# A change to a kernel

A Trainium2 kernel in Tile for eight cores. Each change is traced through the code before it is run; then its result is given, and at the end why.

## The inputs

The reference program's inputs, by name, type and shape, before any split over the cores:

~~~text
x: bfloat16 [4, 32, 32, 16]
L0_conv_M: bfloat16 [32, 32, 1, 32, 32, 1]
L0_conv_Wp: bfloat16 [32, 32, 1, 32, 32, 1]
L0_conv_G: bfloat16 [32, 32, 3, 3, 16, 16]
L1_conv_M: bfloat16 [32, 32, 1, 32, 32, 1]
L1_conv_Wp: bfloat16 [32, 32, 1, 32, 32, 1]
L1_conv_G: bfloat16 [32, 32, 3, 3, 16, 16]
L2_conv_M: bfloat16 [32, 32, 1, 32, 32, 1]
L2_conv_Wp: bfloat16 [32, 32, 1, 32, 32, 1]
L2_conv_G: bfloat16 [32, 32, 3, 3, 16, 16]
L3_conv_h0: bfloat16 [16, 16, 1, 1]
L3_conv_numerators: bfloat16 [4, 16, 16, 8, 8]
L3_conv_denumerator: bfloat16 [16, 16, 8, 8]
~~~

## The kernel

This version passes the check below.

~~~python
import numpy as np
import ml_dtypes
import concourse.bass as bass
import concourse.tile as tile
from concourse import mybir
BF = mybir.dt.bfloat16
F32 = mybir.dt.float32
ALU = mybir.AluOpType
AF = mybir.ActivationFunctionType
AX = mybir.AxisListType
ET = mybir.EngineType
EPS = 1e-5
CORES = ("core_a", "core_b", "hbm")
N_STAGES = 12
OFFS = (0, 1, 2, 3)
def input_shard_spec():
    spec = {}
    for l in range(3):
        spec[f"L{l}_conv_M"] = (CORES, None, None, None, None, None)
        spec[f"L{l}_conv_Wp"] = (CORES, None, None, None, None, None)
        spec[f"L{l}_conv_G"] = (CORES, None, None, None, None, None)
    spec["L3_conv_h0"] = (None, CORES, None, None)
    spec["L3_conv_numerators"] = (None, None, CORES, None, None)
    spec["L3_conv_denumerator"] = (None, CORES, None, None)
    return spec
def _tables():
    bf = ml_dtypes.bfloat16
    p = np.arange(128)
    t = {}
    t["ident"] = np.eye(128, dtype=np.float32).astype(bf)
    slot = np.where(p % 32 < 16, p % 32, 0)
    dm = (slot[:, None] == np.arange(16)[None, :]).astype(np.float32)
    jf = np.concatenate(
        [p[:, None] // 16 == np.arange(8)[None, :], -1.0 * (p[:, None] % 16 == np.arange(16)[None, :])],
        axis=1).astype(np.float32)
    tt, c = (p // 16) % 2, p % 16
    gm = np.zeros((128, 2, 2, 8), np.float32)
    gm[p, 0, tt, c // 2] = 1.0
    gm[p, 1, tt, c // 2] = -1.0
    t["pack"] = np.concatenate(
        [gm.reshape(128, 32), dm, jf, np.stack([tt, 1 - tt], axis=1)], axis=1).astype(np.float32)
    same = (c[:, None] // 2 == c[None, :] // 2)
    t["gsum"] = (same / 2048.0).astype(np.float32)
    neg = np.zeros((4, 16, 32, 16), np.float32)
    for k in range(16):
        neg[:, k, :, k] = -1.0
    t["negi"] = neg.reshape(4, 16, 512).astype(bf)
    t["neg1"] = np.broadcast_to(-np.eye(16, dtype=np.float32).reshape(1, 256), (128, 256)).astype(bf)
    k1, k2 = np.meshgrid(np.arange(32), np.arange(17), indexing="ij")
    k1, k2 = k1.ravel().astype(np.float64), k2.ravel().astype(np.float64)
    tw = np.zeros((65, 2, 640), np.float64)
    w0 = 2 * np.pi / 32
    for s in range(8):
        for u in range(8):
            ph = w0 * (k1 * (s + 1) + k2 * (u + 1))
            tw[s * 8 + u, 0, :544] = np.cos(ph)
            tw[s * 8 + u, 1, :544] = -np.sin(ph)
    for s, u in [(0, j) for j in range(9)] + [(j, 0) for j in range(1, 9)]:
        ph = w0 * (k1 * s + k2 * u)
        tw[64, 0, :544] += np.cos(ph)
        tw[64, 1, :544] += -np.sin(ph)
    tw[64, 0, 544:] = 1.0
    tw = tw.reshape(65, 1280)
    hi = tw.astype(bf)
    t["tw"] = np.stack([hi, (tw - hi.astype(np.float64)).astype(bf)], axis=1).reshape(65, 2560)
    wk = np.where((k2 == 0) | (k2 == 16), 1.0, 2.0) / 1024.0
    s, u = np.meshgrid(np.arange(32), np.arange(32), indexing="ij")
    s, u = s.ravel(), u.ravel()
    ph = w0 * (k1[:, None] * s[None, :] + k2[:, None] * u[None, :])
    ic = np.zeros((2, 640, 1024), np.float64)
    ic[0, :544] = wk[:, None] * np.cos(ph)
    ic[1, :544] = -wk[:, None] * np.sin(ph)
    t["ic"] = ic.reshape(2, 5, 128, 1024).transpose(2, 1, 0, 3).reshape(128, 10240).astype(np.float32).astype(bf)
    u4, v = p // 32, p % 32
    sh = np.zeros((128, 2, 4, 34), np.float32)
    sh[p, 0, u4, v + 1] = 1.0
    sh[p, 1, u4, v] = 1.0
    t["shift"] = sh.reshape(128, 272).astype(bf)
    sel = np.zeros((128, 8, 4, 4), np.float32)
    sel[p, v % 8, u4, v // 8] = 1.0
    t["sel"] = sel.reshape(128, 128).astype(bf)
    ri = np.zeros((8, 128, 4, 4, 32), np.float32)
    v8, i = p // 16, p % 16
    for r in range(8):
        for vb in range(4):
            for q in range(128):
                if i[q] // 2 == r:
                    ri[r, q, vb, i[q] % 2, vb * 8 + v8[q]] = 1.0
    t["ri"] = ri.reshape(8, 128, 512).astype(bf)
    return t
def kernel(tc, ins, outs):
    nc = tc.nc
    out = outs[0]
    tabs = {k: nc.inline_tensor(v, name=f"tab_{k}") for k, v in _tables().items()}
    hp = nc.dram_tensor("h_pad", [16, 2, 32, 64], BF)
    from contextlib import ExitStack
    with ExitStack() as es:
        ctx = es.enter_context
        cst = ctx(tc.sbuf_pool(name="cst", bufs=1))
        wk = ctx(tc.sbuf_pool(name="wk", bufs=2))
        dpool = ctx(tc.sbuf_pool(name="dpool", bufs=3))
        img = ctx(tc.sbuf_pool(name="img", bufs=2))
        psc = ctx(tc.psum_pool(name="psc", bufs=1))
        clk = {"pe": 0.0, "a": 0.0, "d": 0.0}
        freed = [0.0] * 8
        held = set()
        def bank(shape, dt, keep=None):
            i = min((i for i in range(8) if i not in held), key=lambda i: freed[i])
            if keep is not None:
                held.add(i)
                slot_of[keep] = i
            clk["pe"] = max(clk["pe"], freed[i])
            freed[i] = max(clk.values()) + 700
            slot_of["new"] = i
            return psc.tile(shape, dt, name=f"cv{i}")
        slot_of = {}
        def const(name, shape, dt, src, eng):
            tl = cst.tile(shape, dt, name=name)
            eng.dma_start(out=tl[:], in_=src)
            return tl
        X = [[cst.tile([128, 8, 16], BF, name=f"x_{l}_{b}") for b in range(4)] for l in range(3)]
        XO = [[cst.tile([128, 16], BF, name=f"xo_{l}_{b}") for b in range(4)] for l in range(3)]
        XT = [[cst.tile([128, 8, 136], BF, name=f"xt_{l}_{b}") if l or b else None for b in range(4)] for l in range(3)]
        RX = [cst.tile([128, 8, 16], BF, name=f"rx_{b}") for b in range(4)]
        YL = cst.tile([64, 8, 32], BF, name="yl")
        x = ins["x"]
        def load_x(b, eng):
            eng.dma_start(out=X[0][b][:], in_=x[b].rearrange("(k u) v c -> (u v) k c", u=4))
        G = [cst.tile([128, 5, 512], BF, name=f"g_{l}") for l in range(3)]
        taps = {0: (1, 2), 1: (4, 5), 2: (7, 8), 3: (0, 6), 4: (3, 9)}
        def load_g(l, r):
            src = ins[f"L{l}_conv_G"].rearrange("r j h w c f -> r (h w c) j f")
            def go(out, in_):
                nc.sync.dma_start(out=out, in_=in_)
            lo = 32 * r
            dst = G[l][lo:lo + 32].rearrange("p k (j f) -> p k j f", f=16)
            for k in range(3):
                go(dst[:, k], src[r, 48 * k:48 * k + 32])
            go(G[l][lo:lo + 16, 3, :], tabs["negi"][r])
            go(dst[16:32, 3], src[r, 80:96])
            go(dst[0:16, 4], src[r, 32:48])
            go(dst[16:32, 4], src[r, 128:144])
        ones = cst.tile([128, 128], BF, name="ones")
        nc.vector.memset(ones[:], 1.0 / 2048)
        eps = cst.tile([128, 1], F32, name="eps")
        nc.vector.memset(eps[:], EPS)
        warm = cst.tile([128, 1], F32, name="warm")
        load_x(0, nc.sync)
        ident = const("ident", [128, 128], BF, tabs["ident"][:, :], nc.scalar)
        gnat = cst.tile([128, 10, 16, 16], BF, name="gnat")
        nc.sync.dma_start(
            out=gnat[:, 1:10].rearrange("p t c f -> p (t c f)"), in_=ins["L0_conv_G"].rearrange("r j h w c f -> (r j) (h w c f)"))
        nc.scalar.activation(warm[:], eps[:], AF.Sqrt)
        apid = nc.scalar.partition_id()
        for b in (1, 2, 3, 0):
            nc.scalar.dma_start(
                out=XO[0][b][:], in_=x[b, bass.ds(apid * 4, 4)].rearrange("u v c -> (u v) c"))
        HS = {}
        HS["shift"] = const("shift", [128, 2, 136], BF, tabs["shift"][:, :].rearrange("p (h f) -> p h f", h=2), nc.scalar)
        pack = const("pack", [128, 74], F32, tabs["pack"][:, :], nc.sync)
        gmask = pack[:, 0:32].rearrange("p (a h g) -> p a h g", a=2, h=2)
        dmask, jf, edge = pack[:, 32:48], pack[:, 48:72], pack[:, 72:74]
        nc.sync.dma_start(out=gnat[:, 0].rearrange("p c f -> p (c f)"), in_=tabs["neg1"][:, :])
        load_x(1, nc.sync)
        WN, MN, WT, MT, RS = {}, {}, {}, {}, {}
        WB = {}
        def load_wb(l, r, g):
            if l not in WB:
                WB[l] = wk.tile([128, 4, 2, 1024], BF, name="wb")
            src = ins[f"L{l}_conv_Wp"].rearrange("i j a p q b -> i j (a p q b)")[r, 16 + 8 * g:24 + 8 * g]
            nc.sync.dma_start(out=WB[l][:, r, g, :], in_=src.unsqueeze(1).to_broadcast([8, 16, 1024]))
        for r in (0, 2, 1, 3):
            load_wb(0, r, 0)
        def load_wm(l, eng):
            MN[l] = wk.tile([128, 1024], BF, name="mnat")
            WN[l] = wk.tile([128, 1024], BF, name="wnat")
            eng.dma_start(out=MN[l][:], in_=ins[f"L{l}_conv_M"].rearrange("i j a p q b -> (i j) (a p q b)"))
            eng.dma_start(out=WN[l][:], in_=ins[f"L{l}_conv_Wp"].rearrange("i j a p q b -> (i j) (a p q b)"))
        load_x(2, nc.sync)
        for r in (0, 2, 1, 3):
            load_wb(0, r, 1)
        load_x(3, nc.sync)
        load_wm(0, nc.sync)
        pid = nc.sync.partition_id()
        XW2 = [cst.tile([128, 288], BF, name=f"xw_{i}") for i in range(4)]
        for i in (1, 2, 3, 0):
            nc.gpsimd.memset(XW2[i][:], 0.0)
        half = cst.tile([128, 8], F32, name="half")
        nc.gpsimd.memset(half[:], -0.5)
        one1 = cst.tile([128, 1], BF, name="one1")
        nc.gpsimd.memset(one1[:], 1.0)
        Q = [cst.tile([128, 34, 34], BF, name=f"q_{h}") for h in range(2)]
        for q in Q:
            nc.vector.memset(q[:], 0.0)
        A = [[cst.tile([128, 34, 32], BF, name=f"a_{i}_{w}") for w in range(2)] for i in range(2)]
        WZ = [cst.tile([128, 8, 4, 32], BF, name=f"wz_{i}") for i in range(2)]
        FZ = [cst.tile([128, 4, 96], F32, name=f"fz_{i}") for i in range(2)]
        def zeros_early():
            for z in A[1] + A[0][1:]:
                nc.gpsimd.memset(z[:, 0:34:33], 0.0)
        SP = {}
        AD, IMG, R, D, ACC, ST, XD, F = {}, {}, {}, {}, {}, {}, {}, {}
        def use(eng, ns):
            k = "a" if eng is nc.scalar else "d" if eng is nc.vector else None
            if k:
                clk[k] = max(clk[k], clk["pe"]) + ns
        XZ = []
        def zeros_late(n):
            if n == 0:
                for z in WZ + FZ:
                    nc.gpsimd.memset(z[:], 0.0)
                return
            for b in range(4):
                if not b:
                    HS["hs"] = cst.tile([128, 8, 64], BF, name="hs")
                    nc.gpsimd.memset(HS["hs"][:], 0.0)
                z = cst.tile([128, 240], BF, name=f"xz_{b}")
                nc.gpsimd.memset(z[:], 0.0)
                XZ.append(z)
        def gturn(k):
            dst = G[0][:, k].bitcast(F32).rearrange("p (j f) -> p f j", f=8)
            t0, t1 = taps[k]
            src = gnat[:].rearrange("p t c f -> p (t c f)").bitcast(F32).rearrange(
                "p (t c f) -> p f t c", c=16, f=8)[:, :, t0:t1 + 1:t1 - t0, :]
            nc.vector.transpose(dst, src)
        def warm_pe(n):
            junk = bank([128, 512], F32)
            for _ in range(n):
                nc.tensor.matmul(junk[:, 0:128], ones[:], ones[:], start=True, stop=True)
        def turn(l, which):
            nat = (MN if which == "m" else WN)[l]
            ps = bank([128, 8, 128], BF)
            for k in range(8):
                nc.tensor.transpose(ps[:, k, :], nat[:, 128 * k:128 * k + 128], ident[:])
            if which == "m":
                tl = wk.tile([128, 8, 128], BF, name="mt")
                MT[l] = tl
                nc.scalar.copy(tl[:], ps[:])
                use(nc.scalar, 1000)
                freed[slot_of["new"]] = clk["a"] + 100
            else:
                WT[l] = WZ[l % 2]
                nc.vector.tensor_copy(
                    WT[l][:, :, :, 0:16], ps[:].rearrange("p k (r j) -> p k r j", r=4)[:, :, :, 0:16])
                use(nc.vector, 400)
                freed[slot_of["new"]] = clk["d"] + 100
        def rowsum(l):
            ps = bank([128, 1], F32)
            for k in range(8):
                nc.tensor.matmul(ps[:], MT[l][:, k, :], one1[:], start=(k == 0), stop=(k == 7))
            RS[l] = wk.tile([128, 1], F32, name="rs")
            nc.scalar.copy(RS[l][:], ps[:])
        def square(l, b, eng):
            x2 = wk.tile([128, 128], BF, name="x2")
            xf = X[l][b][:].rearrange("p k c -> p (k c)")
            eng.tensor_tensor(out=x2[:], in0=xf, in1=xf, op=ALU.mult)
            ST[l, b] = [x2]
            use(eng, 400)
        def moments(l, b):
            x2 = ST[l, b][0]
            xf = X[l][b][:].rearrange("p k c -> p (k c)")
            ps = bank([128, 2, 128], F32)
            clk["pe"] += 300
            nc.tensor.matmul(ps[:, 0, :], ones[:], xf, start=True, stop=True)
            nc.tensor.matmul(ps[:, 1, :], ones[:], x2[:], start=True, stop=True)
            me = wk.tile([128, 2, 8], F32, name="me")
            nc.vector.tensor_reduce(
                out=me[:], in_=ps[:].rearrange("p q (k g e) -> p q g k e", k=8, g=8), axis=AX.XY, op=ALU.add)
            ST[l, b].append(me)
            use(nc.vector, 330)
            freed[slot_of["new"]] = clk["d"] + 100
        def variance(l, b, eng):
            me = ST[l, b][1]
            va = wk.tile([128, 8], F32, name="va")
            eng.tensor_tensor(out=va[:], in0=me[:, 0], in1=me[:, 0], op=ALU.mult)
            eng.tensor_tensor(out=va[:], in0=me[:, 1], in1=va[:], op=ALU.subtract)
            eng.tensor_scalar(out=va[:], in0=va[:], scalar1=0.0, scalar2=EPS, op0=ALU.max, op1=ALU.add)
            ST[l, b].append(va)
        def affine(l, b, eng):
            _, me, va = ST[l, b]
            ad = cst.tile([128, 2, 8], F32, name=f"ad_{l}_{b}")
            if eng is nc.vector:
                sq = wk.tile([128, 8], F32, name="sq")
                nc.scalar.activation(sq[:], va[:], AF.Sqrt)
                eng.reciprocal(ad[:, 0], sq[:])
            else:
                eng.tensor_tensor(out=ad[:, 0], in0=va[:], in1=half[:], op=ALU.pow)
            eng.tensor_tensor(out=ad[:, 1], in0=me[:, 0], in1=ad[:, 0], op=ALU.mult)
            AD[l, b] = ad
            pr = wk.tile([128, 2, 2, 8], F32, name="pr")
            eng.tensor_tensor(
                out=pr[:], in0=ad[:].unsqueeze(2).to_broadcast([128, 2, 2, 8]),
                in1=gmask, op=ALU.mult)
            ST[l, b].append(pr)
        def columns(l, b):
            pr = ST[l, b][3]
            sd = wk.tile([128, 4], F32, name="sd")
            if l or b:
                src, dst = pr[:].rearrange("p a h g -> p a (h g)"), sd[:, 0:2]
            else:
                src, dst = pr[:].rearrange("p a h g -> p (a h) g"), sd[:]
            nc.vector.tensor_reduce(out=dst, in_=src, axis=AX.X, op=ALU.add)
            ST[l, b].append(sd)
            use(nc.vector, 100)
        def widen(l, b, eng):
            xd = wk.tile([128, 8, 8, 16], BF, name="xd", bufs=1)
            eng.tensor_copy(xd[:], X[l][b][:].unsqueeze(2).to_broadcast([128, 8, 8, 16]))
            XD[l, b] = xd
            use(eng, 335)
        def planes(l, b, rows=((0, 32),)):
            sd = ST[l, b][4]
            pss = []
            for i in range(2):
                xd = XD[l, b]
                ps = bank([128, 32, 32], BF)
                for k in range(8):
                    nc.tensor.transpose(
                        ps[:, 4 * k:4 * k + 4, :].rearrange("p u v -> p (u v)"),
                        xd[:, k].rearrange("p a c -> p (a c)"), ident[:])
                pss.append(ps)
            mine = slot_of["new"]
            q0, q1 = Q
            clk["pe"] += 700
            IMG[l, b] = [None] * 3
            for lo, hi in rows:
                nc.vector.tensor_scalar(
                    out=q1[:, 1 + lo:1 + hi, 1:33], in0=pss[0][:, lo:hi], scalar1=sd[:, 1:2], scalar2=sd[:, 3:4],
                    op0=ALU.mult, op1=ALU.add)
                use(nc.vector, 720)
                nc.scalar.activation(
                    q0[:, 1 + lo:1 + hi, 1:33], pss[-1][:, lo:hi], AF.Identity, bias=sd[:, 2:3], scale=sd[:, 0:1])
                clk["a"] = max(clk["a"], clk["d"])
                use(nc.scalar, 1100)
                freed[mine] = clk["a"] + 100
                yield
        def plane_of(l, b):
            sd = ST[l, b][4]
            pair = A[b % 2]
            src = XT[l][b][:].rearrange("p r (u v) -> p (r u) v", v=34)
            nc.vector.tensor_scalar(
                out=pair[0][:, 1:33], in0=src[:, :, 0:32], scalar1=sd[:, 0:1], scalar2=sd[:, 1:2],
                op0=ALU.mult, op1=ALU.add)
            use(nc.vector, 600)
            nc.scalar.activation(
                pair[1][:, 1:33], src[:, :, 1:33], AF.Identity, bias=sd[:, 1:2], scale=sd[:, 0:1])
            use(nc.scalar, 1000)
            for w in range(2):
                side = pair[w][:, 1:33, 31 * w]
                nc.gpsimd.tensor_scalar(
                    out=side, in0=side, scalar1=edge[:, w:w + 1], scalar2=None, op0=ALU.mult)
            IMG[l, b] = pair + [None]
            down(l, b)
        def down(l, b):
            t = img.tile([128, 32, 32], BF, name="ib")
            src = A[b % 2][1]
            for r in range(4):
                for h in range(2):
                    lo = 32 * r + 16 * h
                    nc.sync.dma_start(
                        out=t[lo:lo + 16], in_=src[32 * r + 16:32 * r + 32, 2 * h:2 * h + 32])
            IMG[l, b][2] = t
        def taps_of(l, b, n, eng, lo=0, hi=34):
            q0, q1 = Q
            hi = min(hi, 32 if n else 34)
            IMG[l, b][0:2] = A[b % 2]
            if n == 0:
                t, in0, in1 = A[b % 2][0], q0[:, :, 0:32], q1[:, :, 1:33]
            elif n == 1:
                t, in0, in1 = A[b % 2][1][:, 1:33], q0[:, 1:33, 1:33], q1[:, 1:33, 2:34]
            else:
                if lo == 0:
                    IMG[l, b][2] = img.tile([128, 32, 32], BF, name="ib")
                t, in0, in1 = IMG[l, b][2], q0[:, 0:32, 2:34], q1[:, 2:34, 2:34]
            eng.tensor_tensor(out=t[:, lo:hi], in0=in0[:, lo:hi], in1=in1[:, lo:hi], op=ALU.add)
            use(eng, 20 * (hi - lo))
        def first(l, bs):
            n = len(bs)
            ps = bank([128, n, 16], F32)
            clk["pe"] += 200 * n
            for i, b in enumerate(bs):
                for k in range(8):
                    nc.tensor.matmul(ps[:, i], MT[l][:, k, :], X[l][b][:, k, :], start=(k == 0), stop=(k == 7))
            f = wk.tile([128, n, 8, 2], F32, name=f"f{n}", bufs=2)
            nc.scalar.copy(f[:].rearrange("p n g e -> p n (g e)"), ps[:])
            use(nc.scalar, 100)
            for i, b in enumerate(bs):
                F[l, b] = f[:, i]
        def first_end(l, b):
            f, ad = F[l, b], AD[l, b]
            sh = [128, 8, 2]
            nc.gpsimd.tensor_tensor(out=f, in0=f, in1=ad[:, 0].unsqueeze(2).to_broadcast(sh), op=ALU.mult)
            t = wk.tile([128, 8], F32, name="ft")
            nc.gpsimd.tensor_scalar(out=t[:], in0=ad[:, 1], scalar1=RS[l][:], scalar2=None, op0=ALU.mult)
            nc.gpsimd.tensor_tensor(out=f, in0=f, in1=t[:].unsqueeze(2).to_broadcast(sh), op=ALU.subtract)
            r = cst.tile([128, 16], F32, name=f"r_{l}_{b}")
            nc.gpsimd.tensor_tensor(out=r[:], in0=f.rearrange("p g e -> p (g e)"), in1=XO[l][b][:], op=ALU.add)
            R[l, b] = r
        def wpart(l, b, ks):
            if 0 in ks:
                ACC[l, b] = bank([128, 16, 16], F32, "acc")
            acc = ACC[l, b][:].rearrange("p j f -> p (j f)")
            for k in ks:
                if k == 7:
                    for g in range(2):
                        for r in range(4):
                            nc.tensor.matmul(
                                acc[32 * r:32 * r + 32, 0:16], FZ[b % 2][:, r, 32 * g:32 * g + 32], jf[:, 8:24],
                                start=False, stop=False, tile_position=(0, 32 * r))
                for r in range(4):
                    nc.tensor.matmul(
                        acc[32 * r:32 * r + 32, :], WT[l][:, k, r, :],
                        D[l, b, k // 4][:, r, 256 * (k % 4):256 * (k % 4) + 256],
                        start=(k == 0), stop=(k == 7), tile_position=(0, 32 * r))
            clk["pe"] += 131 * len(ks) + 330
        def fuse(l, b, eng):
            sp = SP[l, b]
            ss = wk.tile([128, 4, 2], F32, name="ss")
            eng.tensor_tensor(out=ss[:], in0=sp[:, :, :, 0], in1=sp[:, :, :, 1], op=ALU.add)
            fz = FZ[b % 2][:, :, 16:96].rearrange("p r (g s) -> p r g s", s=40)[:, :, :, 0:8]
            sh = [128, 4, 2, 8]
            eng.tensor_tensor(
                out=fz, in0=ss[:].unsqueeze(3).to_broadcast(sh),
                in1=jf[:, 0:8].unsqueeze(1).unsqueeze(1).to_broadcast(sh), op=ALU.mult)
        def wend(l, b, fast):
            acc = ACC[l, b]
            xn = XO[l + 1][b][:] if l < 2 else XZ[b][:, 112:128]
            pr = wk.tile([128, 16, 16], F32, name="prod")
            mask = dmask.unsqueeze(2).to_broadcast([128, 16, 16])
            if fast:
                nc.vector.tensor_tensor(out=pr[:], in0=acc[:], in1=mask, op=ALU.mult)
                sec = wk.tile([128, 16], F32, name="sec")
                nc.vector.tensor_reduce(out=sec[:], in_=pr[:].rearrange("p j f -> p f j"), axis=AX.X, op=ALU.add)
                nc.vector.tensor_tensor(out=xn, in0=R[l, b][:], in1=sec[:], op=ALU.subtract)
            else:
                nc.scalar.copy(pr[:], acc[:])
                use(nc.scalar, 290)
                tt = nc.gpsimd.tensor_tensor
                tt(out=pr[:], in0=pr[:], in1=mask, op=ALU.mult)
                for n in (8, 4, 2, 1):
                    tt(out=pr[:, 0:n], in0=pr[:, 0:n], in1=pr[:, n:2 * n], op=ALU.add)
                tt(out=xn, in0=R[l, b][:], in1=pr[:, 0], op=ALU.subtract)
            held.discard(slot_of["acc"])
            freed[slot_of["acc"]] = max(clk["pe"], clk["a"])
            if l < 2:
                share(X[l + 1][b], xn, sems[4 * l + b])
                widen_own(l + 1, b)
        def widen_own(l, b):
            nc.gpsimd.tensor_copy(
                XW2[b][:].rearrange("p (h q) -> p h q", h=2)[:, :, 0:128].rearrange(
                    "p h (r k) -> p h r k", k=32)[:, :, :, 0:16],
                XO[l][b][:].unsqueeze(1).unsqueeze(1).to_broadcast([128, 2, 4, 16]))
        def turn_own(l, b):
            ps = bank([128, 136], F32)
            for h in range(2):
                nc.tensor.matmul(ps[:], XW2[b][:, 128 * h:128 * h + 128], HS["shift"][:, h], start=(h == 0), stop=(h == 1))
            xt = wk.tile([128, 136], BF, name="xto")
            nc.scalar.copy(xt[:], ps[:])
            use(nc.scalar, 250)
            share(XT[l][b], xt[:], sems[13 + 4 * l + b])
        def share(dst, src, sem, pat="R p f -> S p R f"):
            inc = cc.remote_dma_broadcast_einops(dst[:], src, remote_sem=sem, repeat=pat)
            cc.wait_inc(sem, inc, acquire=[dst[:]])
        def filt_load():
            HS["tw"] = const("tw", [65, 2, 2, 640], BF, tabs["tw"][:, :].rearrange("p (h a f) -> p h a f", h=2, a=2), nc.sync)
            HS["ic"] = cst.tile([128, 5, 2, 1024], BF, name="big")
            HS["sel"] = const("sel", [128, 8, 16], BF, tabs["sel"][:, :].rearrange("p (a f) -> p a f", a=8), nc.sync)
            HS["gsum"] = const("gsum", [128, 128], F32, tabs["gsum"][:, :], nc.sync)
            HS["ri"] = const(
                "ri", [128, 4, 128], BF, tabs["ri"][bass.ds(pid, 1)].rearrange("o p (a f) -> p (o a) f", a=4), nc.sync)
            nat = cst.tile([64, 64], BF, name="tapnat")
            nc.sync.dma_start(out=nat[0:32], in_=ins["L3_conv_denumerator"].rearrange("i j s t -> (i j) (s t)"))
            nc.sync.dma_start(out=nat[32:64], in_=ins["L3_conv_numerators"][0].rearrange("i j s t -> (i j) (s t)"))
            h0 = cst.tile([32, 1], BF, name="h0")
            nc.sync.dma_start(out=h0[:], in_=ins["L3_conv_h0"].rearrange("i j a b -> (i j) (a b)"))
            HS["nat"], HS["h0"] = nat, h0
        def filt_ic(q):
            nc.sync.dma_start(
                out=HS["ic"][:, q].rearrange("p a f -> p (a f)"), in_=tabs["ic"][:, 2048 * q:2048 * q + 2048])
        def filt_spec():
            tp = cst.tile([65, 64], BF, name="taps")
            nc.gpsimd.memset(tp[64:65, 0:32], 1.0)
            nc.gpsimd.memset(tp[64:65, 32:64], 0.0)
            ps = bank([64, 64], BF)
            nc.tensor.transpose(ps[:], HS["nat"][:], ident[0:64, 0:64])
            nc.scalar.copy(tp[0:64, :], ps[:])
            HS["tp"] = tp
        def filt_freq():
            tp = HS["tp"]
            sp = cst.tile([128, 5, 2, 64], F32, name="spec")
            for lo, hi in ((0, 4), (4, 5)):
                ps = bank([128, hi - lo, 2, 64], F32)
                for q in range(lo, hi):
                    for a in range(2):
                        for h in range(2):
                            nc.tensor.matmul(ps[:, q - lo, a, :], HS["tw"][:, h, a, 128 * q:128 * q + 128], tp[:],
                                             start=(h == 0), stop=(h == 1))
                nc.scalar.copy(sp[:, lo:hi], ps[:])
            ar, br = sp[:, :, 0, 0:32], sp[:, :, 0, 32:64]
            ai, bi = sp[:, :, 1, 0:32], sp[:, :, 1, 32:64]
            t = [cst.tile([128, 5, 32], F32, name=f"ht{i}") for i in range(4)]
            hh = cst.tile([128, 5, 2, 32], BF, name="hh")
            HS["hh"], HS["t"] = hh, t
            HS["ops"] = [
                (t[0][:], ar, ar, ALU.mult), (t[1][:], ai, ai, ALU.mult), (t[0][:], t[0][:], t[1][:], ALU.add),
                (t[1][:], br, ar, ALU.mult), (t[2][:], bi, ai, ALU.mult), (t[1][:], t[1][:], t[2][:], ALU.add),
                (hh[:, :, 0, :], t[1][:], t[0][:], ALU.mult),
                (t[2][:], bi, ar, ALU.mult), (t[3][:], br, ai, ALU.mult), (t[2][:], t[2][:], t[3][:], ALU.subtract),
                (hh[:, :, 1, :], t[2][:], t[0][:], ALU.mult)]
        def filt_ops(lo, hi):
            for dst, a, b, op in HS["ops"][lo:hi]:
                nc.gpsimd.tensor_tensor(out=dst, in0=a, in1=b, op=op)
        def filt_rec(q):
            t = HS["t"]
            nc.vector.reciprocal(t[0][:, q], t[0][:, q])
            use(nc.vector, 220)
        def filt_taps():
            ps = bank([128, 256], F32)
            n = 0
            for q in range(5):
                for a in range(2):
                    for g in range(4):
                        nc.tensor.matmul(
                            ps[32 * g:32 * g + 32, :], HS["hh"][:, q, a, :], HS["ic"][:, q, a, 256 * g:256 * g + 256],
                            start=(n == 0), stop=(n == 9), tile_position=(0, 32 * g))
                    n += 1
            hs = HS["hs"]
            nc.scalar.copy(hs[:, :, 32:64], ps[:].rearrange("p (u v) -> p u v", v=32))
            nc.vector.tensor_scalar(
                out=hs[0:32, 0, 32:33], in0=ps[0:32, 0:1], scalar1=HS["h0"][:], scalar2=None, op0=ALU.add)
            for g in range(4):
                nc.sync.dma_start(
                    out=hp[:, :, 8 * g:8 * g + 8, :].rearrange("i j u m -> (i j) u m"), in_=hs[32 * g:32 * g + 32])
            pw = cst.tile([128, 64, 56], BF, name="pw")
            for v8 in range(8):
                nc.sync.dma_start(
                    out=pw[16 * v8:16 * v8 + 16],
                    in_=hp[:, :, :, 8 - v8:64 - v8].rearrange("i j u m -> i (j u) m"))
            HS["pw"] = pw
        def filt_blocks(vb):
            if vb == 0:
                HS["p4"] = cst.tile([128, 4, 32, 2, 32], BF, name="big")
                HS["n3"] = cst.tile([128, 4, 4, 32], BF, name="n3")
            nc.gpsimd.tensor_copy(
                HS["p4"][:, vb].rearrange("p u j t -> p j u t"),
                HS["pw"][:, :, 24 - 8 * vb:56 - 8 * vb].rearrange("p (j u) t -> p j u t", j=2))
        def spread(b):
            ps = bank([128, 16], F32)
            for rho in range(8):
                nc.tensor.matmul(
                    ps[:], XZ[b][:, 112 - 16 * rho:240 - 16 * rho], HS["sel"][:, rho, :],
                    start=(rho == 0), stop=(rho == 7))
            xs = cst.tile([128, 16], BF, name=f"xs_{b}")
            nc.scalar.copy(xs[:], ps[:])
            use(nc.scalar, 200)
            share(RX[b], xs[:], sems[8 + b])
        def sums(b):
            s3 = cst.tile([128, 2], F32, name=f"s3_{b}")
            xf = RX[b][:].rearrange("p r f -> p (r f)")
            junk = wk.tile([128, 128], BF, name="junk")
            nc.scalar.activation(junk[:], xf, AF.Square, accum_out=s3[:, 1:2])
            nc.vector.tensor_reduce(out=s3[:, 0:1], in_=xf, axis=AX.X, op=ALU.add)
            use(nc.scalar, 400)
            use(nc.vector, 200)
            HS["s3", b] = s3
        def group(b, eng):
            ps = bank([128, 2], F32)
            nc.tensor.matmul(ps[:], HS["gsum"][:], HS["s3", b][:], start=True, stop=True)
            me = cst.tile([128, 2], F32, name=f"me3_{b}")
            if eng is nc.vector:
                eng.tensor_copy(me[:], ps[:])
            else:
                nc.scalar.copy(me[:], ps[:])
            va = cst.tile([128, 3], F32, name=f"va3_{b}")
            if eng is nc.vector:
                nc.scalar.activation(va[:, 1:2], ps[:, 1:2], AF.Identity, bias=eps[:])
            eng.tensor_scalar(
                out=va[:, 0:1], in0=me[:, 0:1], scalar1=me[:, 0:1], scalar2=me[:, 1:2], op0=ALU.mult, op1=ALU.min)
            if eng is nc.vector:
                sq = cst.tile([128, 1], F32, name=f"sq3_{b}")
                nc.scalar.activation(sq[:], va[:, 0:1], AF.Sqrt, bias=va[:, 1:2], scale=-1.0)
                eng.reciprocal(va[:, 2:3], sq[:])
                use(nc.scalar, 200)
            else:
                eng.tensor_scalar(
                    out=va[:, 1:2], in0=me[:, 1:2], scalar1=va[:, 0:1], scalar2=EPS, op0=ALU.subtract, op1=ALU.add)
                eng.tensor_tensor(out=va[:, 2:3], in0=va[:, 1:2], in1=half[:, 0:1], op=ALU.pow)
            HS["g3", b] = (me, va)
            use(eng, 300)
        def norm(b, eng):
            me, va = HS["g3", b]
            src = RX[b][:].rearrange("p r (u w) -> p w (r u)", w=4)
            eng.tensor_scalar(
                out=HS["n3"][:, :, b, :], in0=src, scalar1=me[:, 0:1], scalar2=va[:, 2:3],
                op0=ALU.subtract, op1=ALU.mult)
            use(eng, 400)
        def last(lo, hi, sem, parts=(16,)):
            nb = hi - lo
            y = bank([128, nb, 32], F32, f"y{lo}")
            for w in range(4):
                for b in range(lo, hi):
                    nc.tensor.matmul(
                        y[:, b - lo, :], HS["ri"][:, w, :], RX[b][:].rearrange("p r (u w) -> p w (r u)", w=4)[:, w],
                        start=(w == 0 and b == lo), stop=False)
            m = 0
            for top in parts:
                while m < top:
                    for w in range(4):
                        nc.tensor.matmul(
                            y[:, :, 2 * m:32], HS["p4"][:, w, 2 * m:2 * m + 2].rearrange("p d j t -> p (d j t)"),
                            HS["n3"][:, w, lo:hi, 0:32 - 2 * m], start=False, stop=(m == 15 and w == 3))
                    m += 1
                yield
            yh = cst.tile([64, nb, 33], F32, name=f"yh_{lo}")
            nc.gpsimd.memset(yh[:], 0.0)
            nc.scalar.copy(yh[:, :, 1:33], y[64:128])
            ys = cst.tile([64, nb, 32], BF, name=f"ys_{lo}")
            nc.vector.tensor_tensor(out=ys[:], in0=y[0:64], in1=yh[:, :, 0:32], op=ALU.add)
            if nb == 1:
                dst, src, pat = YL, ys[:, 0, :], "R p f -> S p R f"
            else:
                dst, src, pat = YA3, ys[:], "R p b f -> S p R b f"
            share(dst, src, sem, pat)
        def store(b):
            o = wk.tile([32, 32, 8, 2], BF, name="osb", bufs=4)
            for h in range(2):
                z = bank([32, 4, 64], BF)
                for r in range(4):
                    src = YL[:, 4 * h + r, :] if b == 3 else YA3[:, 4 * h + r, b, :]
                    nc.tensor.transpose(z[:, r, :], src, ident[0:64, 0:64])
                dst, src = o[:, :, 4 * h:4 * h + 4, :], z[:].rearrange("s r (j t) -> s t r j", j=2)
                if h:
                    nc.scalar.copy(dst, src)
                else:
                    nc.vector.tensor_copy(dst, src)
            nc.sync.dma_start(out=out[b].rearrange("s t c -> s (t c)"), in_=o[:].rearrange("s t r j -> s (t r j)"))
        YA3 = cst.tile([64, 8, 3, 32], BF, name="ya3")
        bufs_in = [X[l][b][:] for l in range(1, 3) for b in range(4)] + [XT[l][b][:] for l in range(3) for b in range(4) if l or b] + [RX[b][:] for b in range(4)] + [YA3[:], YL[:]]
        with tc.collective(replica_groups=[list(range(8))], shared_outs=bufs_in, sems=25) as cc:
            with tc.manual_schedule(engines={ET.PE, ET.Activation, ET.DVE, ET.Pool, ET.SP}):
                sems = list(cc.sems)
                vec, pool = nc.vector, nc.gpsimd
                warm_pe(14)
                square(0, 0, vec)
                widen(0, 0, vec)
                moments(0, 0)
                warm_pe(12)
                variance(0, 0, vec)
                affine(0, 0, vec)
                columns(0, 0)
                pl = planes(0, 0, ((0, 18), (18, 32)))
                next(pl)
                gturn(0)
                warm_pe(18)
                for b in (1, 2, 3):
                    widen_own(0, b)
                square(0, 1, pool)
                gturn(1)
                taps_of(0, 0, 0, vec, 0, 19)
                gturn(2)
                gturn(3)
                taps_of(0, 0, 1, vec, 0, 18)
                gturn(4)
                taps_of(0, 0, 2, pool, 0, 17)
                list(pl)
                for n, lo in ((0, 19), (1, 18), (2, 17)):
                    taps_of(0, 0, n, pool, lo, 34)
                square(0, 2, pool)
                zeros_early()
                clk["d"] = 3000
                hooks = {}
                def at(st, chunk, fn, *a):
                    hooks.setdefault(8 * st + chunk, []).append((fn, a))
                for st in range(N_STAGES):
                    l, b = divmod(st, 4)
                    l2, b2 = divmod(st + 2, 4)
                    l1, b1 = divmod(st + 1, 4)
                    l0, b0 = divmod(st - 1, 4)
                    c1 = 2 if st else 5
                    if l2 < 3 and st:
                        at(st, 1, square, l2, b2, pool)
                    if st:
                        at(st, c1, fuse, l0, b0, vec)
                    if l1 < 3:
                        at(st, c1, plane_of, l1, b1)
                    if st % 4 == 2 and l < 2:
                        at(st, 0, turn, l + 1, "m")
                    if st % 4 == 2 and l < 2:
                        at(st, c1, rowsum, l + 1)
                    if st % 4 == 0 and st:
                        at(st, c1, turn, l, "w")
                    if st == 1:
                        at(st, c1, rowsum, 0)
                    if st == 8:
                        at(st, c1, filt_taps)
                    if st == 10:
                        at(st, c1, spread, 0)
                    if st == 11:
                        at(st, c1, spread, 1)
                        at(st, c1, group, 0, pool)
                    if 2 <= st < 10:
                        at(st, c1, turn_own, (st - 2) // 4 + 1, b2)
                    if l2 < 3:
                        at(st, c1, moments, l2, b2)
                        if st:
                            at(st, c1, first, l2, [b2] if st > 1 else [0, 1, 2, 3])
                        at(st, c1, variance, l2, b2, pool)
                    if st:
                        at(st, c1, wpart, l0, b0, range(8))
                        if st == 1:
                            at(st, c1, first_end, 0, 0)
                        at(st, c1, wend, l0, b0, st == N_STAGES - 1)
                    if l2 < 3:
                        at(st, 5 if st else 6, affine, l2, b2, pool)
                        at(st, 7, columns, l2, b2)
                        if st > 1:
                            at(st, 7, first_end, l2, b2)
                at(1, 7, first_end, 0, 1)
                at(2, 6, first_end, 0, 2)
                at(2, 7, first_end, 0, 3)
                at(0, 1, turn_own, 0, 1)
                at(0, 1, moments, 0, 1)
                at(0, 1, variance, 0, 1, pool)
                at(0, 2, turn_own, 0, 2)
                at(0, 2, turn_own, 0, 3)
                at(0, 3, affine, 0, 1, vec)
                hooks[5].insert(0, (columns, (0, 1)))
                hooks[8 + 2].insert(0, (turn, (0, "w")))
                hooks[8 + 2].insert(0, (turn, (0, "m")))
                at(0, 6, zeros_late, 0)
                for l in (1, 2):
                    for r in range(4):
                        at(4 * l - 4 + r, 6, load_g, l, r)
                        for g in range(2):
                            at(4 * l - 3 + (r + 1) // 2, 6, load_wb, l, r, g)
                    at(4 * l - 3, 4, load_wm, l, nc.sync)
                for q in range(5):
                    at(4 + q // 2, 7, filt_ic, q)
                at(1, 6, filt_load)
                at(1, 7, zeros_late, 1)
                at(2, 5, filt_spec)
                at(3, 5, filt_freq)
                at(4, 7, filt_ops, 0, 3)
                for q in range(5):
                    at(5, 2 + q, filt_rec, q)
                for i in range(2):
                    at(5 + i, 7, filt_ops, 3 + 4 * i, 5 + 4 * i)
                    at(6 + i, 0, filt_ops, 5 + 4 * i, 7 + 4 * i)
                for st, chunk, vb in ((10, 6, 0), (11, 1, 1), (11, 2, 2), (11, 4, 3)):
                    at(st, chunk, filt_blocks, vb)
                at(10, 6, sums, 0)
                at(11, 2, norm, 0, pool)
                at(11, 3, sums, 1)
                at(11, 4, spread, 2)
                at(11, 4, group, 1, pool)
                at(11, 5, norm, 1, pool)
                at(11, 6, sums, 2)
                at(11, 7, group, 2, pool)
                at(11, 7, wpart, 2, 3, range(0, 6))
                at(11, 7, norm, 2, pool)
                ps_of = {}
                def fused_in(r, q):
                    return (r % 2, 2 + r % 2) if q < 2 * N_STAGES - 1 else (r % 2, 2)
                def is_fused(r, n):
                    return n % 4 in fused_in(r, n // 4)
                fused_at = sorted(5 * n + 4 + OFFS[r] for r in range(4) for n in range(8 * N_STAGES)
                                  if is_fused(r, n))
                total = 8 * N_STAGES
                for t in range(5 * total + max(OFFS)):
                    if t % 5 == 0:
                        for fn, a in hooks.pop(t // 5, []):
                            fn(*a)
                    for r in range(4):
                        tau = t - OFFS[r]
                        if not 0 <= tau < 5 * total:
                            continue
                        n, k = divmod(tau, 5)
                        st, u = divmod(n, 8)
                        l, b = divmod(st, 4)
                        h, u = divmod(u, 4)
                        fused = is_fused(r, n)
                        before = sum(p < u for p in fused_in(r, n // 4))
                        u = before if fused else u - before
                        if k == 0:
                            ps_of[r] = bank([128, 512], F32, r)
                            if r == 0 and n % 4 == 0:
                                D[l, b, h] = dpool.tile([128, 4, 1024], BF, name="d")
                                if h == 0:
                                    SP[l, b] = wk.tile([128, 4, 2, 2], F32, name="sp", bufs=3)
                        ps = ps_of[r]
                        im = IMG[l, b][max(0, k - 2)][32 * r:32 * r + 32]
                        dy = (0, 1, 2, 1, 0)[k]
                        g = G[l][32 * r:32 * r + 32, k, :]
                        if fused:
                            nc.tensor.matmul(
                                ps[:], g[:, 256 + 128 * u:384 + 128 * u],
                                im[:, 16 * h + dy:16 * h + dy + 16, :].rearrange("p u v -> p (u v)"),
                                start=(k == 0), stop=(k == 4), tile_position=(32 * r, 0))
                        else:
                            for c in (0, 1):
                                y = 16 * h + 8 * u + 4 * c + dy
                                nc.tensor.matmul(
                                    ps[:, 256 * c:256 * c + 256],
                                    im[:, y:y + 4, :].rearrange("p u v -> p (u v)"), g[:, 0:256],
                                    start=(k == 0 and c == 0), stop=(k == 4 and c == 1), tile_position=(32 * r, 0))
                        if k == 4:
                            held.discard(slot_of[r])
                        if k == 4 and fused:
                            junk = wk.tile([128, 512], BF, name="fj")
                            nc.vector.scalar_tensor_tensor(
                                out=junk[:], in0=ps[:], scalar=0.0, in1=WB[l][:, r, u, 512 * h:512 * h + 512],
                                op0=ALU.min, op1=ALU.mult, accum_out=SP[l, b][:, r, u, h:h + 1])
                            clk["d"] = max(clk["d"], clk["pe"] + 330) + 602
                            freed[slot_of[r]] = clk["d"] + 60
                        elif k == 4:
                            d = D[l, b, h][:, r, 512 * u:512 * u + 512]
                            now = clk["pe"] + 330
                            while fused_at and fused_at[0] < t:
                                fused_at.pop(0)
                            due = now + 263 * (fused_at[0] - t) if fused_at else 1e12
                            done = max(clk["d"], now) + 598
                            if done + max(0, done - due) < max(clk["a"], now) + 478:
                                clk["d"] = max(clk["d"], now) + 598
                                freed[slot_of[r]] = clk["d"] + 60
                                nc.vector.tensor_scalar(
                                    out=d, in0=ps[:], scalar1=-1.0, scalar2=0.0, op0=ALU.mult, op1=ALU.max)
                            else:
                                clk["a"] = max(clk["a"], now) + 478
                                freed[slot_of[r]] = clk["a"] + 60
                                nc.scalar.activation(d, ps[:], AF.Relu, scale=-1.0)
                    clk["pe"] += 263
                fuse(2, 3, vec)
                wpart(2, 3, range(6, 8))
                wend(2, 3, True)
                early = last(0, 3, sems[12], (6, 16))
                next(early)
                spread(3)
                next(early)
                sums(3)
                list(early)
                group(3, vec)
                norm(3, vec)
                list(last(3, 4, sems[13]))
                for b in range(4):
                    store(b)
~~~

## The check

Each version is built for the chip and then run in the instruction-level simulator with its race detector on. The run must end, and the outputs must be finite and agree with the reference within bounds. A version can fail by a data race, a semaphore race, a deadlock, NaN or inf, wrong values, a read of memory that it has not written, or a refusal by the build. The simulator fills memory that was never written with NaN and refuses most reads of bytes that still belong to an earlier tile. Tile gives a tile its slot at its first write; tiles of one tag take their slots in the order in which the code first writes them, while other ready work may be reordered; a deadlock over slots is found when the kernel is built. The race detector takes semaphore waits and drains, with what follows from them, as order. Queue order serves between TensorE's matmuls and transposes, except in the row-tile case below; on another engine it does not order a compute instruction's write after an earlier compute instruction's read, whatever the distance. It also counts as data races, when nothing orders them, two engines on one PSUM bank and 32-partition quadrant, reads included; two matmuls from different row tiles of one tiling mode into one bank and quadrant; and two Pool instructions in which different Q7 cores both read or both write the same 16 partitions, the cores being counted from each operand's start partition. A wait on an engine's compute instruction covers its earlier compute instructions. Most reads of SBUF or PSUM bytes last written under another tensor's name are refused, padding included.

## Change 1, to the kernel above

~~~diff
--- before.py
+++ after.py
@@ -140,6 +140,10 @@
             go(dst[16:32, 3], src[r, 80:96])
             go(dst[0:16, 4], src[r, 32:48])
             go(dst[16:32, 4], src[r, 128:144])
+        apid = nc.gpsimd.partition_id()
+        for b in (1, 2, 3, 0):
+            nc.gpsimd.dma_start(
+                out=XO[0][b][:], in_=x[b, bass.ds(apid * 4, 4)].rearrange("u v c -> (u v) c"))
         ones = cst.tile([128, 128], BF, name="ones")
         nc.vector.memset(ones[:], 1.0 / 2048)
         eps = cst.tile([128, 1], F32, name="eps")
@@ -148,13 +152,11 @@
         load_x(0, nc.sync)
         ident = const("ident", [128, 128], BF, tabs["ident"][:, :], nc.scalar)
         gnat = cst.tile([128, 10, 16, 16], BF, name="gnat")
-        nc.sync.dma_start(
-            out=gnat[:, 1:10].rearrange("p t c f -> p (t c f)"), in_=ins["L0_conv_G"].rearrange("r j h w c f -> (r j) (h w c f)"))
+        gsrc = ins["L0_conv_G"].rearrange("r j h w c f -> (r j) (h w c f)")
+        for lo, hi in ((0, 5), (5, 9)):
+            nc.sync.dma_start(
+                out=gnat[:, 1 + lo:1 + hi].rearrange("p t c f -> p (t c f)"), in_=gsrc[:, 256 * lo:256 * hi])
         nc.scalar.activation(warm[:], eps[:], AF.Sqrt)
-        apid = nc.scalar.partition_id()
-        for b in (1, 2, 3, 0):
-            nc.scalar.dma_start(
-                out=XO[0][b][:], in_=x[b, bass.ds(apid * 4, 4)].rearrange("u v c -> (u v) c"))
         HS = {}
         HS["shift"] = const("shift", [128, 2, 136], BF, tabs["shift"][:, :].rearrange("p (h f) -> p h f", h=2), nc.scalar)
         pack = const("pack", [128, 74], F32, tabs["pack"][:, :], nc.sync)
@@ -323,13 +325,16 @@
             clk["pe"] += 700
             IMG[l, b] = [None] * 3
             for lo, hi in rows:
-                nc.vector.tensor_scalar(
-                    out=q1[:, 1 + lo:1 + hi, 1:33], in0=pss[0][:, lo:hi], scalar1=sd[:, 1:2], scalar2=sd[:, 3:4],
-                    op0=ALU.mult, op1=ALU.add)
-                use(nc.vector, 720)
+                if lo == 0:
+                    nc.vector.tensor_scalar(
+                        out=q1[:, 1 + lo:1 + hi, 1:33], in0=pss[0][:, lo:hi], scalar1=sd[:, 1:2], scalar2=sd[:, 3:4],
+                        op0=ALU.mult, op1=ALU.add)
+                    use(nc.vector, 520)
                 nc.scalar.activation(
-                    q0[:, 1 + lo:1 + hi, 1:33], pss[-1][:, lo:hi], AF.Identity, bias=sd[:, 2:3], scale=sd[:, 0:1])
-                clk["a"] = max(clk["a"], clk["d"])
+                    q0[:, 1 + lo:1 + hi, 1:33], pss[1][:, lo:hi], AF.Identity, bias=sd[:, 2:3], scale=sd[:, 0:1])
+                if lo:
+                    nc.scalar.activation(
+                        q1[:, 1 + lo:1 + hi, 1:33], pss[0][:, lo:hi], AF.Identity, bias=sd[:, 3:4], scale=sd[:, 1:2])
                 use(nc.scalar, 1100)
                 freed[mine] = clk["a"] + 100
                 yield
@@ -650,18 +655,19 @@
                 pl = planes(0, 0, ((0, 18), (18, 32)))
                 next(pl)
                 gturn(0)
-                warm_pe(18)
+                taps_of(0, 0, 0, vec, 0, 19)
+                list(pl)
                 for b in (1, 2, 3):
                     widen_own(0, b)
+                    turn_own(0, b)
+                warm_pe(18)
                 square(0, 1, pool)
                 gturn(1)
-                taps_of(0, 0, 0, vec, 0, 19)
                 gturn(2)
                 gturn(3)
                 taps_of(0, 0, 1, vec, 0, 18)
                 gturn(4)
                 taps_of(0, 0, 2, pool, 0, 17)
-                list(pl)
                 for n, lo in ((0, 19), (1, 18), (2, 17)):
                     taps_of(0, 0, n, pool, lo, 34)
                 square(0, 2, pool)
@@ -675,7 +681,7 @@
                     l2, b2 = divmod(st + 2, 4)
                     l1, b1 = divmod(st + 1, 4)
                     l0, b0 = divmod(st - 1, 4)
-                    c1 = 2 if st else 5
+                    c1 = 2 if st else 4
                     if l2 < 3 and st:
                         at(st, 1, square, l2, b2, pool)
                     if st:
@@ -717,15 +723,12 @@
                 at(1, 7, first_end, 0, 1)
                 at(2, 6, first_end, 0, 2)
                 at(2, 7, first_end, 0, 3)
-                at(0, 1, turn_own, 0, 1)
                 at(0, 1, moments, 0, 1)
-                at(0, 1, variance, 0, 1, pool)
-                at(0, 2, turn_own, 0, 2)
-                at(0, 2, turn_own, 0, 3)
-                at(0, 3, affine, 0, 1, vec)
-                hooks[5].insert(0, (columns, (0, 1)))
-                hooks[8 + 2].insert(0, (turn, (0, "w")))
-                hooks[8 + 2].insert(0, (turn, (0, "m")))
+                at(0, 1, variance, 0, 1, vec)
+                at(0, 1, affine, 0, 1, vec)
+                at(0, 2, columns, 0, 1)
+                at(0, 7, turn, 0, "m")
+                at(0, 7, turn, 0, "w")
                 at(0, 6, zeros_late, 0)
                 for l in (1, 2):
                     for r in range(4):
@@ -759,7 +762,7 @@
                 at(11, 7, norm, 2, pool)
                 ps_of = {}
                 def fused_in(r, q):
-                    return (r % 2, 2 + r % 2) if q < 2 * N_STAGES - 1 else (r % 2, 2)
+                    return (r % 2, 2 + r % 2) if q < 2 * N_STAGES - 1 else ((0, 1), (0, 2), (0, 1), (1, 2))[r]
                 def is_fused(r, n):
                     return n % 4 in fused_in(r, n // 4)
                 fused_at = sorted(5 * n + 4 + OFFS[r] for r in range(4) for n in range(8 * N_STAGES)
@@ -839,6 +842,10 @@
                 list(early)
                 group(3, vec)
                 norm(3, vec)
-                list(last(3, 4, sems[13]))
-                for b in range(4):
+                late = last(3, 4, sems[13], (6, 16))
+                next(late)
+                for b in range(3):
                     store(b)
+                list(late)
+                for b in (3,):
+                    store(b)
~~~

### Trace

1. The hunks, in order.
- The four `XO[0][b]` loads move from the scalar queue to the Pool queue, and `apid` comes from `nc.gpsimd`.
- The `gnat[:, 1:10]` load becomes two DMAs, for column blocks 0..4 and 5..8.
- `planes`: for the second row range, ACT now also writes `q1` from `pss[0]`. DVE only does `lo == 0`.
- Prologue: `taps_of(0,0,0,…)` and `list(pl)` move ahead. `turn_own(0,b)` for b=1..3 moves before the loop (tag `xto`, sems 14..16). `warm_pe(18)` moves later.
- `c1` at stage 0 goes from 5 to 4.
- Hooks: `variance`/`affine` of (0,1) run on DVE at chunk 1, `columns(0,1)` at chunk 2, `turn(0,"m")` and `turn(0,"w")` at (0,7).
- `fused_in` in the last half stage becomes `((0,1),(0,2),(0,1),(1,2))[r]`, affecting `D`, `SP` and the matmul schedule.
- The tail: `last(3,4,…)` is split by `(6, 16)`, with stores 0..2 between the parts.

2. Loads. The source `x[b, ds(apid*4,4)]` gives 4·32 = 128 rows of 16, equal to `XO[0][b]`. The Trainium skill's DMA page allows plain copies on the Pool queue. The readers are `widen_own` and `first_end`, on tracked tiles. The `gnat` split: `gnat[:,1:6]` takes columns 0..1279 and `gnat[:,6:10]` takes 1280..2303. Together they are 9·256 = 2304 columns, with nothing missing. Closed.

3. `planes`. Is the new ACT operation right? DVE computed `in*sd[1] + sd[3]`, and ACT computes `scale*in + bias` with `scale=sd[:,1:2], bias=sd[:,3:4]`. The values are the same. ACT and DVE now read one bank, `pss[0]`, and concurrent reads collide (the Trainium skill's PSUM page counts read against read). Both go through one tile, and Tile serialises same-bank pairs of two engines within a tensor, so the ACT read follows the DVE read. Between `next(pl)` and `list(pl)` only `gturn(0)` and `taps_of` run, and neither calls `bank`. So no new tile of either `cv` tag is written before the second read. Closed.

4. Rows for the early taps. The first range writes q rows 1..18. `taps_of(0,0,0,vec,0,19)` reads rows 0..18, where row 0 is from the memset. The second range writes rows 19..32. Tap 1 on 0:18 reads rows 1..18, and tap 2 on 0:17 reads q0 rows 0..16 and q1 rows 2..18. The remainder follows `list(pl)`. `IMG[0,0] = [None]*3` runs only in the first `next`. Closed.

5. `turn_own` early. `XW2[b]` is written by `widen_own(0,b)` one line before, over the Pool memset. `HS["shift"]` is loaded. The `xto` tag has two slots. The third copy waits until the send of b=1 has read its slot, and that send was issued earlier in every core's code. Semaphores 13+b = 14, 15, 16 keep one use each. `XT[0][1]` is shared before `plane_of(0,1)` at chunk 4. No cycle appears.

6. Stage 0 hooks. `ST[0,1]` grows in the needed order: `x2` before the loop, `me`, `va` and `pr` at chunk 1, `sd` at chunk 2, and `plane_of(0,1)` reads `sd` at chunk 4. `moments(0,2)` at chunk 4 has `square(0,2)` from before the loop. Slots: `me` and `va` of b=2 reuse those of b=0, already read by `affine(0,0)`. `sd` of b=2 at chunk 7 reuses b=0's, already read by `list(pl)`. `turn(0,"w")` writes `WZ[0][…,0:16]` at (0,7); could a later memset erase it? `zeros_late(0)` is at (0,6), so it comes first. `MT[0]` at (0,7) precedes `first` and `rowsum` at (1,2). Closed.

7. `fused_in` at q = 23, that is n = 92..95. Each row has two fused and two unfused positions, so both `u` values of `D` and `SP` are produced in the end. The question is when. The unfused positions are:
- r=0: 2, 3.
- r=1: 1, 3.
- r=2: 2, 3.
- r=3: 0, 3.

The early reader is `at(11, 7, wpart, 2, 3, range(0, 6))`, keyed 8·11+7 = 95. It is called at t = 475, before that t's work. For k = 4 and 5 it reads `D[2,3,1][:, r, 0:256]` and `[256:512]`, which is all of unfused `u = 0` for every r.

A row's unfused result is issued at `k == 4`, t = 5n + 4 + OFFS[r]. For `u = 0`:
- r=0: n=94, t = 470+4+0 = 474, before 475.
- r=1: n=93, t = 465+4+1 = 470, before.
- r=2: n=94, t = 470+4+2 = 476, after 475.
- r=3: n=92, t = 460+4+3 = 467, before.

With the old `(r % 2, 2)`, row 2 had unfused positions 1 and 3, so its `u = 0` was issued at t = 465+4+2 = 471, in time.

8. Does anything else write row 2's first 512 columns earlier? The only writers of `D` are the two statements on `d = D[l, b, h][:, r, 512 * u:512 * u + 512]`. For n=94, u=2, `before` = 2, so `u = 0`; that is the write at t = 476. The fused positions 0 and 1 write only `junk` and `SP`. So the matmul for k=4, r=2 stands in the code before the only write of its moving operand. Tile derives dependencies from code order, so the write becomes a write-after-read and cannot be pulled ahead. `D[2,3,1]` is the 24th `d` tile of three slots, taking its slot from the 21st. Its row-2 bytes therefore still belong to an earlier tile.

9. The tail. `last(3,4,…)` holds its bank as `y3`, so the stores cannot take it. `next(late)` runs m = 0..5, and `list(late)` runs 6..15 and the share. `store(0..2)` reads `YA3`, shared by `list(early)` on every core before that point. `osb` has four slots. Closed.

10. Weighing. Everything outside the new `fused_in` table closes. At t = 475 `wpart` with k=4, r=2 reads `D[2,3,1][:, 2, 0:256]`, whose write is issued at t = 476. This holds on every schedule. The forecast is a refused read of bytes that this tile has not yet written and that belong to an earlier one.

Verdict before the run: it reads memory that it has not written, or goes out of bounds (chance of passing: 4 in 100).

### Result

The version read memory that it had not written, or went out of bounds.

~~~text
concourse.bass_interp.WorkerFailure: Worker process crashed during simulation: 1 (exit code 1), 2 (exit code 1), 3 (exit code 1), 4 (exit code 1), 6 (exit code 1), 7 (exit code 1), 8 (exit code 1)
Worker 1 raised RuntimeError: Attempt to read data for sbuf tensor d_5632 (id: 492) accessed memory that's potentially conflicting with
- d_4963 (line 789, id: 444)
(The other workers' errors are in this exception's `raised`, and on stderr.)
~~~

## Trying a fix

Steps 7 and 8 found it: `d_5632` is `D[2,3,1]`, the 24th `d` tile, and `d_4963`, the tile named as conflicting, is likely the 21st, `D[2,2,0]`, by three-slot rotation. Row 2's `u = 0` must be issued before t = 475; positions 1 and 3 unfused give 471.

~~~diff
--- before.py
+++ after.py
@@ -763,5 +763,5 @@
                 ps_of = {}
                 def fused_in(r, q):
-                    return (r % 2, 2 + r % 2) if q < 2 * N_STAGES - 1 else ((0, 1), (0, 2), (0, 1), (1, 2))[r]
+                    return (r % 2, 2 + r % 2) if q < 2 * N_STAGES - 1 else ((0, 1), (0, 2), (0, 2), (1, 2))[r]
                 def is_fused(r, n):
                     return n % 4 in fused_in(r, n // 4)
~~~

With row 2 at `(0, 2)`, the four `u = 0` writes are issued at t = 474, 470, 471 and 467, all before `wpart` at 475; the `u = 1` writes precede the call after the loop. Each row keeps two fused and two unfused results, so `SP` stays complete. The patch adds no tile or semaphore. The remaining risk is a fault in the moved prologue or the split tail that the early stop hid. Chance of passing: 86 in 100.

The patched version passed the check.

The run confirms that row 2's table entry was the whole fault in the simulator; the patched version was not run on a chip. The patch cures it: row 2's first unfused result now precedes the read in the code. It gives up the change's new entry for row 2, which returns to the old pair; the other three entries stay. Any pair for row 2 that leaves position 0 or 1 unfused would serve in the code too, untested.

## Why change 1 failed

Tile derives dependencies from code order, so a read that stands in the code before the only write of its bytes cannot be served by that write; the stated check refuses most such reads, this matmul's among them, while the slot's bytes belong to an earlier tile. Before the change, `(r % 2, 2)` left position 0 or 1 unfused in every row, which put each `u = 0` write ahead of the hook. On a chip the matmul would multiply stale bytes of the older tile and give wrong sums (not run); this follows from the code.

The trace in hindsight. The forecast held, and by the real cause. Steps 7 and 8 decided it, and both hold. The issue times, the old table's time for row 2, the 2304 `gnat` columns and semaphores 14 to 16 agree when recounted. The patched version keeps the early `turn_own`, the ACT write of `q1`, the split `gnat` load and the split tail, so the doubts closed in steps 2 to 6 and 9 are settled for the simulator only. None of those hunks was tested alone.

To carry over. When a table that decides at which loop position a piece of a tile is produced is changed, recompute the issue time of every piece, row by row with its offset, and compare it with every read of that piece, here the hook that reads the tile before the loop ends.
